# A change to a kernel

A Trainium2 kernel in Tile for eight cores. Each change is traced through the code before it is run; then its result is given, and at the end why.

## The inputs

From the reference program:

~~~python
kernel_name = 'mk_seq_postln_d1_jaxref_r8_5bcde5'
_drawn_inputs = setup_float32
def setup_float32(seed: int=0):
    np.random.seed(seed)
    _w = jnp.asarray
    def _L0_attn_setup():
        import jax, jax.numpy as jnp
        import numpy as np
        HEADS = 64
        DIM_HEAD = 64
        SCALE = DIM_HEAD ** (-0.5)
        EPS = 1e-06
        key = jax.random.key(0)
        ks = jax.random.split(key, 6)
        b, s, dim = (2, 512, 128)
        inner = HEADS * DIM_HEAD
        std = 0.02
        return {'x': jax.random.normal(ks[0], (b, s, dim), dtype=jnp.float32), 'Wq': jax.random.normal(ks[1], (dim, inner), dtype=jnp.float32) * std, 'Wk': jax.random.normal(ks[2], (dim, inner), dtype=jnp.float32) * std, 'Wv': jax.random.normal(ks[3], (dim, inner), dtype=jnp.float32) * std, 'Wo': jax.random.normal(ks[4], (inner, dim), dtype=jnp.float32) * std, 'bo': jnp.zeros((dim,), dtype=jnp.float32)}
    _L0_attn_in = _L0_attn_setup()
    def _L0_ffn_setup():
        import jax, jax.numpy as jnp
        import numpy as np
        BLOCK = 16
        _GRID = jnp.array([0.0, 0.5, 1.0, 1.5, 2.0, 3.0, 4.0, 6.0], dtype=jnp.float32)
        _MID = jnp.array([0.25, 0.75, 1.25, 1.75, 2.5, 3.5, 5.0], dtype=jnp.float32)
        def fp4_quant_dequant(x):
            shape = x.shape
            xb = x.reshape(shape[:-1] + (shape[-1] // BLOCK, BLOCK))
            scale = jnp.max(jnp.abs(xb), axis=-1, keepdims=True) / 6.0
            scale = jnp.maximum(scale, jnp.float32(1e-12))
            xn = xb / scale
            idx = jnp.searchsorted(_MID, jnp.abs(xn))
            q = _GRID[idx] * jnp.sign(xn) * scale
            return q.reshape(shape)
        def fp4_linear(x, w):
            xq = fp4_quant_dequant(x)
            wq = fp4_quant_dequant(w)
            return jnp.einsum('bsk,nk->bsn', xq, wq)
        key = jax.random.key(0)
        k1, k2, k3, k4 = jax.random.split(key, 4)
        H, I = (128, 352)
        x = jax.random.normal(k1, (4, 512, H), dtype=jnp.float32)
        w_gate = jax.random.normal(k2, (I, H), dtype=jnp.float32) * 0.02
        w_up = jax.random.normal(k3, (I, H), dtype=jnp.float32) * 0.02
        w_down = jax.random.normal(k4, (H, I), dtype=jnp.float32) * 0.02
        return {'x': x, 'w_gate': w_gate, 'w_up': w_up, 'w_down': w_down}
    _L0_ffn_in = _L0_ffn_setup()
    _d = {'L0_attn_x': _L0_attn_in['x'], 'L0_attn_Wq': _L0_attn_in['Wq'], 'L0_attn_Wk': _L0_attn_in['Wk'], 'L0_attn_Wv': _L0_attn_in['Wv'], 'L0_attn_Wo': _L0_attn_in['Wo'], 'L0_attn_bo': _L0_attn_in['bo'], 'L0_ffn_w_gate': _L0_ffn_in['w_gate'], 'L0_ffn_w_up': _L0_ffn_in['w_up'], 'L0_ffn_w_down': _L0_ffn_in['w_down']}
    _x0 = _d['L0_attn_x']
    _d['L0_attn_x'] = jax.random.normal(jax.random.fold_in(jax.random.key(0), 1), (32, 256, 128), dtype=_x0.dtype)
    del _x0
    return _d
def setup_float32(seed=0):
    import zlib
    import numpy as np
    out = dict(_drawn_inputs(seed))
    spreads = {'L0_attn_bo': (0.0, 0.1)}
    factors = {'L0_attn_Wk': 5.071, 'L0_ffn_w_gate': 5.777, 'L0_ffn_w_up': 5.683, 'L0_ffn_w_down': 5.703}
    for name, (base, spread) in spreads.items():
        noise = np.random.default_rng([zlib.crc32(name.encode()), seed]).standard_normal(out[name].shape)
        drawn = base * np.exp(spread * noise) if base else spread * noise
        out[name] = jnp.asarray(drawn.astype(out[name].dtype))
    for name, factor in factors.items():
        out[name] = (out[name] * factor).astype(out[name].dtype)
    return out
def setup_inputs():
    return {k: jnp.asarray(v).astype(jnp.bfloat16) for k, v in setup_float32(0).items()}
~~~

## The kernel

This version passes the check below. Parts that the changes do not touch are left out, as marked.

~~~python
# ... lines 1 to 3 stand in the diff
dt = mybir.dt
ACT = mybir.ActivationFunctionType
ALU = mybir.AluOpType
AX = mybir.AxisListType
F32, BF, FH, I32 = dt.float32, dt.bfloat16, dt.float16, dt.int32
NCH = 4
H = 64
GROUPS = [7, 7, 7, 7, 6, 6, 6, 6, 6, 6]
KSLOT = 10
# ... lines 13 to 30 stand in the diff
        self.skip_if = self.allow = self.on_commit = self.on_assign = None
        self.done, self.end, self.eng = False, 0.0, None
# ... lines 33 to 41 stand in the diff
    def lat(a, b):
        if a == b:
            return {"PE": 0.0, "ACT": 0.05, "DVE": 0.13, "POOL": 0.1}[a]
        return 0.2 if a == "PE" else 0.07 if b == "PE" else 0.12
    def schedule(self, res):
        free = {"PE": 0.0, "ACT": 0.0, "DVE": 0.0, "POOL": 0.0}
        tok = {k: [0.0] * n for k, n in res.items()}
        mode = None
        state, cnt = {-1: 0}, {}
        users = {}
        for o in self.ops:
            o.nd = sum(1 for d in o.deps)
            for d in o.deps:
                users.setdefault(id(d), []).append(o)
        ready = []
        out = []
        work = {"PE": 0.0, "ACT": 0.0, "DVE": 0.0, "POOL": 0.0}
        def assign(o):
            ready.append(o)
# ... lines 61 to 67 stand in the diff
        def finish(o):
            o.done = True
            for u in users.get(id(o), ()):
                u.nd -= 1
                if u.nd == 0:
                    assign(u)
        for o in self.ops:
# ... lines 75 to 77 left out
        while left:
# ... lines 79 to 84 left out
            for o in ready:
                need = {}
                for r in o.acq:
                    need[r] = need.get(r, 0) + 1
                if any(len(tok[r]) < n for r, n in need.items()):
                    continue
                tr = max([sorted(tok[r])[n - 1] for r, n in need.items()], default=0.0)
                for eng, dur, fn in o.options:
                    est = max([free[eng], o.t0, tr] + [d.end + self.lat(d.eng, eng) for d in o.deps])
                    sw = 0.0
# ... lines 95 to 101 stand in the diff
            _, est, o, dur, fn = best[eng]
            ready.remove(o)
            for r in o.acq:
                tok[r].remove(min(tok[r]))
            o.eng, o.start, o.end = eng, est, est + dur
            work[eng] -= dur
            if eng == "PE":
                mode = o.mode
# ... lines 110 to 123 left out
                o.end = t
            free[eng] = o.end
            for r in o.rel:
                tok[r].append(o.end + 0.07)
            if o.on_commit:
                o.on_commit(eng)
            out.append((est, len(out), fn))
            finish(o)
# ... lines 132 to 140 stand in the diff
def kernel(tc, ins, outs):
    nc = tc.nc
    ins = {k: v[tuple([slice(None)] * len(v.shape))] for k, v in ins.items()}
    x = ins["L0_attn_x"].flatten_outer_dims()
    out = outs[0][:, :, :].flatten_outer_dims()
    with ExitStack() as st:
        cst = st.enter_context(tc.tile_pool(name="cst", bufs=1))
        big = st.enter_context(tc.tile_pool(name="big", bufs=2))
# ... lines 149 to 176 stand in the diff
        nc.vector.tensor_copy(out=identh[:], in_=ident[:])
# ... lines 178 to 188 stand in the diff
        EN = {DV: nc.vector, PO: nc.gpsimd}
        ST = {}
        def pj(shape, dtype, name, key):
            ST[key] = ps.tile(shape, dtype, name=name, tag="pj", bufs=4)
            return ST[key]
        def xt_pe(c):
# ... lines 195 to 203 stand in the diff
            for k in range(4):
                w = W[wname][:, (h0 + k) * 64:(h0 + k + 1) * 64]
                for s in range(2):
                    nc.tensor.matmul(p[64 * s:64 * s + 64, k], lhsT=w, rhs=xT[:, c, :, 64 * s:64 * s + 64], start=True, stop=True)
        def relu_dve(out, in_):
            nc.vector.tensor_scalar(out=out, in0=in_, scalar1=0.0, scalar2=None, op0=ALU.max)
        def k_dve(c, o):
# ... lines 211 to 213 left out
            dst = ST["accb", c][:, len(KA[c])] if i == len(kd) - 1 else acc[:]
# ... lines 215 to 220 left out
        def k_pe(c, gi, o):
            if ("accb", c) not in ST:
                ST["acc", c] = wrk.tile([128, 4, 128], F32, name="acc", bufs=1)
                ST["accb", c] = wrk.tile([128, KSLOT, 4, 128], FH, name="accb", bufs=1)
            proj("Wk", c, gi * 4, ("K", c, gi))
        NA = {c: 0 for c in range(NCH)}
        KD = {c: [] for c in range(NCH)}
        KA = {c: [] for c in range(NCH)}
# ... lines 229 to 238 left out
        def ks_act(c):
            ST["ks", c] = wrk.tile([128, 1, 128], FH, name="ks")
            nc.scalar.copy(out=ST["ks", c][:, 0], in_=ST["kp", c][:])
        KS, VE, QE, ATP, WOL = {}, {}, {}, {}, {}
        def add_k(c):
            ev = []
            last = None
# ... lines 246 to 253 stand in the diff
                e.allow = lambda eng, c=c: eng == DV or NA[c] < KSLOT - 1
                e.on_assign = lambda eng, c=c: NA.__setitem__(c, NA[c] + (eng == AC))
                ev.append(e)
            prev = None
            for i in range(4):
                prev = g.op([(PE, 0.62, lambda c=c, i=i: ks_pe(c, i, i + 1))], ev + ([prev] if prev else []), T("KS", c, i / 4), mode="C", cols=1150, bon=BON["KS"], acq=["pj"] if i == 0 else [])
            KS[c] = g.op([(AC, 0.16, lambda c=c: ks_act(c))], [prev], T("KS", c, 1), rel=["pj"])
        def v_alloc(c):
            if ("V", c) not in ST:
                ST["V", c] = big.tile([128, 65, 128], FH, name="V")
            return ST["V", c]
        def q_alloc(c):
            if ("Q", c) not in ST:
                ST["Q", c] = big.tile([128, 128, 64], FH, name="Q")
            return ST["Q", c]
        def ksb(c):
            return ST["ks", c][:].to_broadcast([128, 4, 128])
        def add_v(c):
            free = ATP.get(c - 2, [])
# ... lines 273 to 279 stand in the diff
                    nc.scalar.copy(out=v_alloc(c)[:, gi * 4:gi * 4 + 4], in_=ST["V", c, gi][:])
# ... lines 281 to 289 stand in the diff
            free = ATP.get(c - 2, [])
# ... lines 291 to 306 stand in the diff
            for s in range(n):
# ... lines 308 to 325 stand in the diff
                ST["tmp"] = wrk.tile([128, KSLOT, 4, 128], FH, name="accb", bufs=1)[:].rearrange("p a b c -> p (a b c)").bitcast(F32)[:, 0:1792].rearrange("p (m r n j) -> p m r n j", m=2, r=2, n=7)
            ST["at2", c, gi] = ST["tmp"][:, i, :, :n]
            nc.scalar.copy(out=ST["at2", c, gi], in_=ST["at", c, gi][:, :, :n, 0:64])
        TMPN = [0]
        def add_att(c):
            ATP[c] = []
            oe = []
# ... lines 333 to 344 stand in the diff
                    m.acq = ["tmp"]
                    oe[-1] = g.op([(PO, 0.27 * n, lambda c=c, gi=gi: at_o(c, gi, PO, ST["at2", c, gi]))], [m], pr, rel=["tmp"])
            return oe
        def wo_pe(c, b):
            if b == 0:
                if c < 2:
                    y = ps.tile([128, 2, 512], F32, name="y", tag="at", bufs=2)
                    ST["y", c] = [y[:, 0, 0:128], y[:, 1, 0:128]]
                else:
                    ST["y", c] = [pj([128, 128], F32, "yu", ("yu", c, u))[:] for u in range(2)]
            y, O = ST["y", c], ST["O", c]
            for j in range(b * 8, b * 8 + 8):
# ... lines 357 to 369 stand in the diff
            def s3():
                return src().rearrange("p (b k) -> p b k", k=16)
            def o1():
                X["am"] = wrk.tile([128, nb], F32, name="am" + tag)
                nc.vector.tensor_reduce(out=X["am"][:], in_=s3(), axis=AX.X, op=ALU.max, apply_absolute_value=True)
            def o2():
                X["sc"] = wrk.tile([128, nb], F32, name="sc" + tag)
                nc.vector.tensor_scalar(out=X["sc"][:], in0=X["am"][:], scalar1=(1.0 + 2.0 ** -22) / 6.0, scalar2=1e-12, op0=ALU.mult, op1=ALU.max)
            def o3():
                X["rc"] = wrk.tile([128, nb], F32, name="rc" + tag)
                nc.vector.reciprocal(out=X["rc"][:], in_=X["sc"][:])
            def o4(eng):
                X["v"] = wrk.tile([128, n], F32, name="v" + tag, tag="qv", bufs=QB)
                EN[eng].tensor_tensor(out=X["v"][:].rearrange("p (b k) -> p b k", k=16), in0=s3(), in1=X["rc"][:].unsqueeze(2).to_broadcast([128, nb, 16]), op=ALU.mult)
            def o5():
                X["A"] = wrk.tile([128, n], F32, name="A" + tag, tag="qP", bufs=QB)
                nc.scalar.activation(out=X["A"][:], in_=X["v"][:], func=ACT.Abs, scale=2.0 ** 22 - 4.0)
            def o6():
                X["t"] = wrk.tile([128, n], F32, name="t" + tag, tag="qt", bufs=QB)
                nc.vector.scalar_tensor_tensor(out=X["t"][:], in0=X["A"][:], scalar=1.5 * 2.0 ** 22, in1=X["v"][:], op0=ALU.max, op1=ALU.subtract)
            def o7():
                nc.vector.scalar_tensor_tensor(out=X["v"][:], in0=X["A"][:], scalar=1.5 * 2.0 ** 22, in1=X["t"][:], op0=ALU.max, op1=ALU.subtract)
            def o8(eng):
                o = outt()
                EN[eng].tensor_tensor(out=o.rearrange("p (b k) -> p b k", k=16), in0=X["v"][:].rearrange("p (b k) -> p b k", k=16), in1=X["sc"][:].unsqueeze(2).to_broadcast([128, nb, 16]), op=ALU.mult)
# ... lines 395 to 409 stand in the diff
                for t in range(3):
                    nc.tensor.transpose(tp[:, t * 128:(t + 1) * 128], wq8[:, k * 384 + t * 128:k * 384 + (t + 1) * 128], identh[:])
            def d_t():
                tp = pj([128, 3, 128], BF, "tpw", ("tpw", 2))
                for t in range(3):
                    m = 128 if t < 2 else 96
                    nc.tensor.transpose(tp[:m, t], wd8[:, t * 128:t * 128 + m], ident[:])
# ... lines 417 to 426 left out
        def add_ln(X, key, zdep, us, pr, out, deps2=[]):
            n = len(us)
            ops = []
            for u in us:
                def st1(u=u):
                    X["bst", key, u] = wrk.tile([128, 6], F32, name="bst", bufs=4)
                    nc.vector.bn_stats(out=X["bst", key, u][:], in_=X[key][:, u - us[0]])
                def st2(u=u):
                    if ("mv", key) not in X:
                        X["mv", key] = wrk.tile([128, n, 2], F32, name="mv%d" % n, bufs=4)
                    nc.vector.bn_aggr(out=X["mv", key][:, u - us[0]], in_=X["bst", key, u][:])
                a = g.op([(DV, 0.2, st1)], zdep, pr)
                ops.append(g.op([(DV, 0.075, st2)], [a], pr))
            def r1():
                X["rs", key] = wrk.tile([128, n], F32, name="rs%d" % n, bufs=4)
                nc.gpsimd.tensor_scalar(out=X["rs", key][:], in0=X["mv", key][:, :, 1], scalar1=1e-5, scalar2=None, op0=ALU.add)
            def r2():
                nc.gpsimd.tensor_tensor(out=X["rs", key][:], in0=X["rs", key][:], in1=nhalf[:, 0:n], op=ALU.pow)
# ... lines 445 to 457 stand in the diff
            tg = "%d" % n
# ... lines 459 to 477 stand in the diff
                    nc.tensor.transpose(X["tp"][:, u], X["xq"][:, u * 128:(u + 1) * 128], identh[:])
# ... lines 479 to 486 stand in the diff
                    X["ga", u] = pj([128, 352], F32, "ga", ("ga", c, u))
                    X["up", u] = pj([128, 352], F32, "up", ("up", c, u))
                    for nm, w in (("ga", "g"), ("up", "u")):
                        nc.tensor.matmul(X[nm, u][:], lhsT=X["xqT"][:, u - u0], rhs=WT[w][:, 0:352], start=True, stop=True)
                def si(u=u):
                    X["sg", u] = wrk.tile([128, 352], F32, name="sg", bufs=1)
                    nc.scalar.activation(out=X["sg", u][:], in_=X["ga", u][:], func=ACT.Silu)
                def hh(u=u):
                    if "h" not in X:
# ... lines 496 to 508 stand in the diff
                    for t in range(3):
                        m = 128 if t < 2 else 96
                        nc.tensor.transpose(X["tph"][:m, t, u], X["hq"][:, u, t * 128:t * 128 + m], ident[:])
            def t4():
                X["hqT"] = wrk.tile([128, 3, n, 128], BF, name="hqT" + tg, tag="hqT", bufs=HB)
# ... lines 514 to 520 stand in the diff
                    for t in range(3):
                        m = 128 if t < 2 else 96
                        nc.tensor.matmul(X["dn"][:, u], lhsT=X["hqT"][:m, t, u], rhs=WT["d"][:m, t], start=t == 0, stop=t == 2)
            def z2():
# ... lines 525 to 532 stand in the diff
        for c in range(NCH):
# ... lines 534 to 556 stand in the diff
~~~

## The check

Each version is built for the chip and then run in the instruction-level simulator with its race detector on. The run must end, and the outputs must be finite and agree with the reference within bounds. A version can fail by a data race, a semaphore race, a deadlock, NaN or inf, wrong values, a read of memory that it has not written, or a refusal by the build. The simulator fills memory that was never written with NaN and refuses most reads of bytes that still belong to an earlier tile. Tile gives a tile its slot at its first write; tiles of one tag take their slots in the order in which the code first writes them, while other ready work may be reordered; a deadlock over slots is found when the kernel is built.

## Change 1, to the kernel above

~~~diff
--- before.py
+++ after.py
@@ -1,3 +1,4 @@
+import struct
 from contextlib import ExitStack
 import concourse.bass as bass
 from concourse import masks, mybir
@@ -13,18 +14,24 @@
 QB = 1
 HB = 1
 UNIT = 0.265
-PERIOD = 25.0
-BIAS = 0.5
-PRW = 0.03
+PERIOD = 28.5
+BIAS = {'K': [-1.01, -0.66, 0.91, 1.96], 'V': [-0.49, 0.72, 0.14, 0.3], 'Q': [2.63, 0.69, 1.82, 2.53], 'M': [0.52, 2.39, 4.03, 1.23], 'F': [-0.08, 0.01, 2.71, -1.6]}
+PRW = 0.031
+STARVE = 0.163
+LA = 0.011
 TICK = 3.4133
-SWP = 0.3
-BON = {"K": 0.0, "KS": 0.0, "V": 0.0, "Q": 0.0, "A": 0.6, "W": 0.2, "F": 0.6, "WQ": 0.0}
+SWP = 0.161
+BON = {'K': -0.09, 'KS': -0.28, 'V': 0.03, 'Q': 0.14, 'A': 0.81, 'W': 0.19, 'F': 0.62, 'WQ': 0.19}
+BASE = {'K': -1.11, 'KS': -0.55, 'V': 0.12, 'Q': 0.19, 'A': 1.51, 'W': 2.32, 'F': 3.05, 'WQ': 0.56}
+SPAN = {'K': 1.11, 'KS': 0.09, 'V': 0.69, 'Q': 1.07, 'A': 0.86, 'W': 0.02, 'F': 1.01, 'WQ': 0.48}
+EPS = 8e-6 / 64
+def bf16(v):
+    b = struct.unpack("<I", struct.pack("<f", v))[0]
+    return struct.unpack("<f", struct.pack("<I", (b + 0x8000) & 0xFFFF0000))[0]
 def T(kind, c, f):
-    base = {"K": -0.9, "KS": -0.3, "V": 0.0, "Q": 0.1, "A": 1.0, "W": 1.95, "F": 2.2, "WQ": 0.9}[kind]
-    span = {"K": 0.5, "KS": 0.1, "V": 0.8, "Q": 0.85, "A": 0.9, "W": 0.3, "F": 1.0, "WQ": 0.6}[kind]
-    return (c + base + span * f) * PERIOD
+    return (c + BASE[kind] + SPAN[kind] * f) * PERIOD
 def DMA_T(nm, g):
-    return {"Wk": 12.6, "Wv": 15.8, "Wq": 19.0}[nm] + 0.8 * (g // 4)
+    return {"Wk": 12.0 if g < 4 else 13.4, "Wv": 17.2, "Wq": 20.2}[nm] + 0.8 * (g // 4)
 class Op:
     def __init__(self, options, deps, pr, mode, acq, rel, t0):
         self.options, self.deps, self.pr, self.mode, self.acq, self.rel, self.t0 = options, list(deps), pr, mode, list(acq), list(rel), t0
@@ -33,9 +40,9 @@
 class Graph:
     def __init__(self):
         self.ops = []
-    def op(self, options, deps, pr, mode=None, acq=(), rel=(), t0=0.0, cols=0, bon=0.0):
+    def op(self, options, deps, pr, mode=None, acq=(), rel=(), t0=0.0, cols=0, bon=0.0, cons=None, bias=0.0):
         o = Op(options, deps, pr, mode, acq, rel, t0)
-        o.cols, o.bon = cols, bon
+        o.cols, o.bon, o.cons, o.bias = cols, bon, cons, bias
         self.ops.append(o)
         return o
     @staticmethod
@@ -61,7 +68,8 @@
             if o.skip_if and o.skip_if():
                 return
             cand = [p for p in o.options if not o.allow or o.allow(p[0])]
-            o.options = [min(cand, key=lambda p: free[p[0]] + work[p[0]] + p[1] + (BIAS if p[0] == "DVE" and len(cand) > 1 else 0.0))]
+            now = max([d.end for d in o.deps], default=0.0)
+            o.options = [min(cand, key=lambda p: max(now, free[p[0]]) + work[p[0]] + p[1] + (o.bias if p[0] == "DVE" else 0.0))]
             work[o.options[0][0]] += o.options[0][1]
             if o.on_assign:
                 o.on_assign(o.options[0][0])
@@ -95,7 +103,7 @@
                     if eng == "PE":
                         sw = 0.17 if mode and o.mode != mode else 0.0
                         est = max(est, free[eng] + sw)
-                    key = self.key(eng, o, est, sw, free)
+                    key = self.key(eng, o, est, sw, free, work)
                     if eng not in best or key < best[eng][0]:
                         best[eng] = (key, est, o, dur, fn)
             eng = min(best, key=lambda e: best[e][1])
@@ -132,9 +140,12 @@
             left -= 1
         self.free = free
         return [fn for _, _, fn in sorted(out, key=lambda e: e[:2])]
-    def key(self, eng, o, est, sw, free):
+    def key(self, eng, o, est, sw, free, work):
         if eng == "PE":
-            return (est + (SWP if sw else 0.0) + PRW * o.pr - o.bon, o.pr)
+            starve = 0.0
+            if o.cons:
+                starve = max(0.0, min(1.0, (est + o.cons[1] - free[o.cons[0]] - work[o.cons[0]]) / 0.5)) * STARVE
+            return (est + (SWP if sw else 0.0) + PRW * o.pr - o.bon - starve, o.pr)
         return (max(est, free[eng] + 0.1), o.pr)
 def input_shard_spec():
     return {"L0_attn_x": (("core_a", "core_b", "hbm"), None, None)}
@@ -149,28 +160,41 @@
         wrk = st.enter_context(tc.tile_pool(name="wrk", bufs=2))
         ps = st.enter_context(tc.tile_pool(name="ps", bufs=1, space=bass.MemoryType.PSUM))
         xn = cst.tile([128, NCH, 2, 128], BF, name="xn")
-        nc.sync.dma_start(out=xn[:], in_=x.rearrange("(c p u) d -> p c u d", p=128, u=2))
+        xr = cst.tile([128, 2, 128], BF, name="xr")
+        xv = x[0:768, :].rearrange("(c p u) d -> p c u d", p=128, u=2)
+        wst = big.tile([128, 64, 2, 64], FH, name="O", bufs=2)
+        wsf = wst[:].rearrange("p a b c -> p (a b c)")
+        wraw, wq8, wd8 = wsf[:, 0:1120].bitcast(BF), wsf[:, 1120:1888], wsf[:, 1888:2240].bitcast(BF)
+        W = {nm: cst.tile([128, 4096], BF, name=nm) for nm in ("Wk", "Wv", "Wq")}
+        nc.sync.dma_start(out=xn[:, 0], in_=xv[:, 0])
+        def wload(nm, s):
+            nc.sync.dma_start(out=W[nm][:, s * 1024:(s + 1) * 1024], in_=ins["L0_attn_" + nm][:, s * 1024:(s + 1) * 1024])
+        wload("Wk", 0)
         bo_b = cst.tile([128, 128], BF, name="bo_b")
-        nc.scalar.dma_start(out=bo_b[:], in_=ins["L0_attn_bo"].unsqueeze(0).to_broadcast([128, 128]))
-        W = {}
-        for nm in ("Wk", "Wv", "Wq"):
-            W[nm] = cst.tile([128, 4096], BF, name=nm)
-            for s in range(4):
-                nc.sync.dma_start(out=W[nm][:, s * 1024:(s + 1) * 1024], in_=ins["L0_attn_" + nm][:, s * 1024:(s + 1) * 1024])
+        nc.scalar.dma_start(out=xn[:, 1:3], in_=xv[:, 1:3])
+        for k, nm in enumerate(("L0_ffn_w_gate", "L0_ffn_w_up")):
+            v = wraw[:, k * 384:(k + 1) * 384].rearrange("p (t d) -> p t d", d=128)
+            nc.scalar.dma_start(out=v[:, 0:2], in_=ins[nm][0:256, :].rearrange("(t p) d -> p t d", p=128))
+            nc.scalar.dma_start(out=v[0:96, 2], in_=ins[nm][256:352, :])
+        nc.scalar.dma_start(out=wraw[:, 768:1120], in_=ins["L0_ffn_w_down"][:, :])
+        for s in range(1, 4):
+            wload("Wk", s)
+        for s in range(4):
+            wload("Wv", s)
+        for s in range(4):
+            wload("Wq", s)
+        x3 = x[768:1024, :].rearrange("(h u r s) d -> r h s u d", h=2, u=2, r=2)
+        for r in range(2):
+            for h in range(2):
+                nc.sync.dma_start(out=xn[64 * r + 32 * h:64 * r + 32 * h + 32, 3], in_=x3[r, h])
+        nc.sync.dma_start(out=xr[:], in_=x[768:1024, :].rearrange("(h q) d -> q h d", q=128))
+        nc.sync.dma_start(out=bo_b[:], in_=ins["L0_attn_bo"].unsqueeze(0).to_broadcast([128, 128]))
         Wo2 = cst.tile([128, 64, 128], BF, name="Wo2")
         wo = ins["L0_attn_Wo"].rearrange("(i j) n -> i j n", i=64)
         nc.sync.dma_start(out=Wo2[0:64], in_=wo)
         nc.sync.dma_start(out=Wo2[64:128], in_=wo)
-        wst = big.tile([128, 64, 2, 64], FH, name="O", bufs=2)
-        wsf = wst[:].rearrange("p a b c -> p (a b c)")
-        wraw, wq8, wd8 = wsf[:, 0:1120].bitcast(BF), wsf[:, 1120:1888], wsf[:, 1888:2240].bitcast(BF)
         nc.gpsimd.memset(wraw[96:128, 256:384], 0.0)
         nc.gpsimd.memset(wraw[96:128, 640:768], 0.0)
-        for k, nm in enumerate(("L0_ffn_w_gate", "L0_ffn_w_up")):
-            v = wraw[:, k * 384:(k + 1) * 384].rearrange("p (t d) -> p t d", d=128)
-            nc.sync.dma_start(out=v[:, 0:2], in_=ins[nm][0:256, :].rearrange("(t p) d -> p t d", p=128))
-            nc.sync.dma_start(out=v[0:96, 2], in_=ins[nm][256:352, :])
-        nc.sync.dma_start(out=wraw[:, 768:1120], in_=ins["L0_ffn_w_down"][:, :])
         ident = cst.tile([128, 128], BF, name="ident")
         masks.make_identity(nc, ident[:])
         identh = cst.tile([128, 128], FH, name="identh")
@@ -178,11 +202,24 @@
         ident64 = cst.tile([128, 128], FH, name="ident64")
         nc.vector.tensor_scalar(out=ident64[:], in0=ident[:], scalar1=1.0 / 64, scalar2=None, op0=ALU.mult)
         xb = cst.tile([128, NCH, 2, 128], F32, name="xb")
-        nc.gpsimd.tensor_tensor(out=xb[:], in0=xn[:], in1=bo_b[:].unsqueeze(1).unsqueeze(1).to_broadcast([128, NCH, 2, 128]), op=ALU.add)
+        bob = bo_b[:].unsqueeze(1)
+        def xb_lo():
+            nc.gpsimd.tensor_tensor(out=xb[:, 0:3], in0=xn[:, 0:3], in1=bob.unsqueeze(1).to_broadcast([128, 3, 2, 128]), op=ALU.add)
+        def xb_hi():
+            nc.gpsimd.tensor_tensor(out=xb[:, 3], in0=xr[:], in1=bob.to_broadcast([128, 2, 128]), op=ALU.add)
+        e1 = cst.tile([128, 64], BF, name="e1")
+        nc.gpsimd.memset(e1[:], 1.0)
+        e2 = cst.tile([128, 8], BF, name="e2")
+        ehi = bf16(EPS / 32)
+        for p in (0, 64):
+            nc.gpsimd.memset(e2[p:p + 32], ehi)
+            nc.gpsimd.memset(e2[p + 32:p + 64], EPS / 32 - ehi)
+        zero2 = cst.tile([128, 2], F32, name="zero2")
+        nc.gpsimd.memset(zero2[:], 0.0)
         nhalf = cst.tile([128, 2], F32, name="nhalf")
         nc.gpsimd.memset(nhalf[:], -0.5)
         xT = cst.tile([128, NCH, 2, 128], BF, name="xT")
-        ores = [cst.tile([128, 2, 128], BF, name=f"ores{c}") for c in range(NCH)]
+        ores = [cst.tile([128, 2 if c < NCH - 1 else 1, 128], BF, name=f"ores{c}") for c in range(NCH + 1)]
         WT = {"g": cst.tile([128, 384], FH, name="WgT"), "u": cst.tile([128, 384], FH, name="WuT"), "d": cst.tile([128, 3, 128], BF, name="WdT")}
         g = Graph()
         PE, AC, DV, PO = "PE", "ACT", "DVE", "POOL"
@@ -195,9 +232,16 @@
             tp = pj([128, 2, 128], BF, "tp", ("tp", c))
             for u in range(2):
                 nc.tensor.transpose(tp[:, u], xn[:, c, u], ident[:])
+        wup = wsf[:, 4096:4608].bitcast(BF)
+        nc.vector.memset(wup, 0.0)
+        def warm():
+            p = pj([128, 512], F32, "pw", "pw")
+            for k in range(9):
+                nc.tensor.matmul(p[:], lhsT=wup[:, 0:128], rhs=wup, start=True, stop=True)
+        g.op([(PE, 3.9, warm)], [], -1.0, mode="A", cols=4608, t0=8.9)
         XT = []
         for c in range(NCH):
-            o = g.op([(PE, 0.22, lambda c=c: xt_pe(c))], [], c * 0.1, mode="A", cols=256, acq=["pj"], t0=11.4)
+            o = g.op([(PE, 0.22, lambda c=c: xt_pe(c))], [], c * 0.1, mode="A", cols=256, acq=["pj"], t0=11.2 + (0.9 if c in (1, 2) else 13.0 if c == 3 else 0.0))
             XT.append(g.op([(AC, 0.27, lambda c=c: nc.scalar.copy(out=xT[:, c], in_=ST["tp", c][:]))], [o], c * 0.1, rel=["pj"]))
         def proj(wname, c, h0, key):
             p = pj([128, 4, 128], F32, "pj", key)
@@ -246,8 +290,8 @@
             for gi in range(16):
                 pr = T("K", c, gi / 16)
                 deps = [XT[c]] + ([KS[c - 1]] if c else [])
-                o = g.op([(PE, UNIT, lambda c=c, gi=gi: k_pe(c, gi, None))], deps, pr, mode="B", cols=512, acq=["pj"], t0=DMA_T("Wk", gi), bon=BON["K"])
-                e = g.op([], [o], pr, rel=["pj"])
+                o = g.op([(PE, UNIT, lambda c=c, gi=gi: k_pe(c, gi, None))], deps, pr, mode="B", cols=512, acq=["pj"], t0=DMA_T("Wk", gi), bon=BON["K"], cons=("ACT", LA))
+                e = g.op([], [o], pr, rel=["pj"], bias=BIAS["K"][c])
                 e.g = gi
                 e.options = [(AC, 0.478, lambda c=c, e=e: k_act(c, e)), (DV, 0.602, lambda c=c, e=e: k_dve(c, e))]
                 e.on_commit = lambda eng, c=c, e=e: (KA if eng == AC else KD)[c].append(e)
@@ -273,7 +317,7 @@
             VE[c] = [g.op([(AC, 0.2, lambda c=c: nc.scalar.copy(out=v_alloc(c)[:, 64:65], in_=ST["ks", c][:])), (PO, 0.35, lambda c=c: nc.gpsimd.tensor_copy(out=v_alloc(c)[:, 64:65], in_=ST["ks", c][:]))], [KS[c]] + free, T("V", c, 0))]
             for gi in range(16):
                 pr = T("V", c, gi / 16)
-                o = g.op([(PE, UNIT, lambda c=c, gi=gi: proj("Wv", c, gi * 4, ("V", c, gi)))], [XT[c]] + free, pr, mode="B", cols=512, acq=["pj"], t0=DMA_T("Wv", gi), bon=BON["V"])
+                o = g.op([(PE, UNIT, lambda c=c, gi=gi: proj("Wv", c, gi * 4, ("V", c, gi)))], [XT[c]] + free, pr, mode="B", cols=512, acq=["pj"], t0=DMA_T("Wv", gi), bon=BON["V"], cons=("ACT", LA))
                 def v_dve(c=c, gi=gi):
                     nc.vector.tensor_tensor(out=v_alloc(c)[:, gi * 4:gi * 4 + 4], in0=ST["V", c, gi][:], in1=ksb(c), op=ALU.mult)
                 def v_act(c=c, gi=gi):
@@ -281,9 +325,9 @@
                 def v_mul(eng, c=c, gi=gi):
                     vs = v_alloc(c)[:, gi * 4:gi * 4 + 4]
                     EN[eng].tensor_tensor(out=vs, in0=vs, in1=ksb(c), op=ALU.mult)
-                e = g.op([(AC, 0.478, v_act), (DV, 0.602, v_dve)], [o], pr, rel=["pj"])
+                e = g.op([(AC, 0.478, v_act), (DV, 0.602, v_dve)], [o], pr, rel=["pj"], bias=BIAS["V"][c])
                 e.allow = lambda eng, c=c: eng == AC or KS[c].done
-                m = g.op([(PO, 1.107, lambda f=v_mul: f(PO)), (DV, 0.34, lambda f=v_mul: f(DV))], [e, KS[c]], pr)
+                m = g.op([(PO, 1.107, lambda f=v_mul: f(PO)), (DV, 0.34, lambda f=v_mul: f(DV))], [e, KS[c]], pr, bias=BIAS["M"][c])
                 m.skip_if = lambda e=e: e.eng == DV
                 VE[c].append(m)
         def add_q(c):
@@ -291,16 +335,17 @@
             QE[c] = []
             for gi in range(16):
                 pr = T("Q", c, gi / 16)
-                o = g.op([(PE, UNIT, lambda c=c, gi=gi: proj("Wq", c, gi * 4, ("Q", c, gi)))], [XT[c]] + free, pr, mode="B", cols=512, acq=["pj"], t0=DMA_T("Wq", gi), bon=BON["Q"])
+                o = g.op([(PE, UNIT, lambda c=c, gi=gi: proj("Wq", c, gi * 4, ("Q", c, gi)))], [XT[c]] + free, pr, mode="B", cols=512, acq=["pj"], t0=DMA_T("Wq", gi), bon=BON["Q"], cons=("ACT", LA))
                 def dst(c=c, gi=gi):
                     return q_alloc(c)[:, :, gi * 4:(gi + 1) * 4].rearrange("p t h -> p h t")
-                QE[c].append(g.op([(AC, 0.478, lambda d=dst, c=c, gi=gi: nc.scalar.activation(out=d(), in_=ST["Q", c, gi][:], func=ACT.Relu)), (DV, 0.602, lambda d=dst, c=c, gi=gi: relu_dve(d(), ST["Q", c, gi][:]))], [o], pr, rel=["pj"]))
-        ATT = [(0, 7), (7, 7), (14, 7), (21, 7), (28, 6), (34, 6), (40, 6), (46, 6), (52, 6), (58, 6)]
+                QE[c].append(g.op([(AC, 0.478, lambda d=dst, c=c, gi=gi: nc.scalar.activation(out=d(), in_=ST["Q", c, gi][:], func=ACT.Relu)), (DV, 0.602, lambda d=dst, c=c, gi=gi: relu_dve(d(), ST["Q", c, gi][:]))], [o], pr, rel=["pj"], bias=BIAS["Q"][c]))
+        ATT = [[(0, 7), (7, 7), (14, 7), (21, 7), (28, 6), (34, 6), (40, 6), (46, 6), (52, 6), (58, 6)],
+               [(0, 7), (7, 7), (14, 6), (20, 6), (26, 6), (32, 7), (39, 7), (46, 6), (52, 6), (58, 6)]]
         def at_pe(c, gi):
             if ("O", c) not in ST:
                 ST["O", c] = big.tile([128, 64, 2, 64], FH, name="O", bufs=2)
             Q, V = ST["Q", c], ST["V", c]
-            s0, n = ATT[gi]
+            s0, n = ATT[c == NCH - 1][gi]
             at = ps.tile([128, 2, 512], F32, name="at", tag="at", bufs=2)
             a4 = at[:, :, 0:455].rearrange("p r (n j) -> p r n j", j=65)
             ST["at", c, gi] = a4
@@ -308,18 +353,19 @@
                 for r in range(2):
                     for u in range(2):
                         tk = u * 64 + s0 + s
-                        nc.tensor.matmul(a4[64 * u:64 * u + 64, r, s], lhsT=Q[64 * r:64 * r + 64, tk], rhs=V[64 * r:64 * r + 64, :, tk], start=True, stop=True)
+                        nc.tensor.matmul(a4[64 * u:64 * u + 64, r, s], lhsT=Q[64 * r:64 * r + 64, tk], rhs=V[64 * r:64 * r + 64, :, tk], start=s == 0, stop=False, skip_group_check=True)
+            for r in range(2):
+                for u in range(2):
+                    nc.tensor.matmul(a4[64 * u:64 * u + 64, r, 0:n, 64], lhsT=e1[64 * r:64 * r + 64], rhs=e2[64 * r:64 * r + 64, 0:n], start=False, stop=True, skip_group_check=True)
         def at_n1(c, gi):
-            n = ATT[gi][1]
+            n = ATT[c == NCH - 1][gi][1]
             ST["rc", c, gi] = wrk.tile([128, 2, 7], F32, name="nrm", bufs=4)[:, :, :n]
-            nc.vector.tensor_scalar(out=ST["rc", c, gi], in0=ST["at", c, gi][:, :, :n, 64], scalar1=8e-6 / 64, scalar2=None, op0=ALU.add)
-        def at_n2(c, gi):
-            nc.vector.reciprocal(out=ST["rc", c, gi], in_=ST["rc", c, gi])
+            nc.vector.reciprocal(out=ST["rc", c, gi], in_=ST["at", c, gi][:, :, :n, 64])
         def at_o(c, gi, eng, src):
-            s0, n = ATT[gi]
+            s0, n = ATT[c == NCH - 1][gi]
             EN[eng].tensor_tensor(out=ST["O", c][:].rearrange("p j r s -> p r s j")[:, :, s0:s0 + n, :], in0=src, in1=ST["rc", c, gi].unsqueeze(3).to_broadcast([128, 2, n, 64]), op=ALU.mult)
         def at_cp(c, gi):
-            n = ATT[gi][1]
+            n = ATT[c == NCH - 1][gi][1]
             i = TMPN[0] % 2
             TMPN[0] += 1
             if "tmp" not in ST:
@@ -333,12 +379,11 @@
             ofree = WOL.get(c - 2, []) + (wres if c == 1 else [])
             for gi in range(10):
                 pr = T("A", c, gi / 10)
-                n = ATT[gi][1]
-                o = g.op([(PE, 0.035 * n + 0.03, lambda c=c, gi=gi: at_pe(c, gi))], VE[c] + QE[c] + ofree, pr, mode="C", cols=65 * n, bon=BON["A"], acq=["at"])
+                n = ATT[c == NCH - 1][gi][1]
+                o = g.op([(PE, 0.035 * n + 0.06, lambda c=c, gi=gi: at_pe(c, gi))], VE[c] + QE[c] + ofree, pr, mode="C", cols=65 * n + 60, bon=BON["A"], cons=("DVE", LA), acq=["at"])
                 ATP[c].append(o)
-                a1 = g.op([(DV, 0.08, lambda c=c, gi=gi: at_n1(c, gi))], [o], pr)
-                a2 = g.op([(DV, 0.16, lambda c=c, gi=gi: at_n2(c, gi))], [a1], pr)
-                m = g.op([(DV, 0.145 * n, lambda c=c, gi=gi: at_o(c, gi, DV, ST["at", c, gi][:, :, :ATT[gi][1], 0:64]))], [a2], pr, rel=["at"])
+                a2 = g.op([(DV, 0.16, lambda c=c, gi=gi: at_n1(c, gi))], [o], pr)
+                m = g.op([(DV, 0.145 * n, lambda c=c, gi=gi: at_o(c, gi, DV, ST["at", c, gi][:, :, :ATT[c == NCH - 1][gi][1], 0:64]))], [a2], pr, rel=["at"])
                 oe.append(m)
                 if c == NCH - 1 and gi % 3 == 2:
                     m.options = [(AC, 0.12 * n, lambda c=c, gi=gi: at_cp(c, gi))]
@@ -357,13 +402,28 @@
                 for r in range(2):
                     for u in range(2):
                         nc.tensor.matmul(y[u][64 * r:64 * r + 64], lhsT=O[64 * u:64 * u + 64, j, r], rhs=Wo2[64 * u:64 * u + 64, j], start=j == 0, stop=j == 63)
+        def wo_half(h, b):
+            c = NCH - 1
+            if b == 0:
+                ST["y3", h] = [pj([128, 128], F32, "yu", ("yu", c, h, u))[:] for u in range(2)]
+            y, O = ST["y3", h], ST["O", c]
+            for j in range(b * 8, b * 8 + 8):
+                for r in range(2):
+                    for u in range(2):
+                        q = 64 * u + 32 * r
+                        nc.tensor.matmul(y[u][q:q + 32], lhsT=O[64 * u:64 * u + 64, j, r, 32 * h:32 * h + 32], rhs=Wo2[64 * u:64 * u + 64, j], start=j == 0, stop=j == 63)
+        def add_wo_half(h, oe):
+            prev = None
+            for b in range(8):
+                prev = g.op([(PE, 0.56, lambda b=b: wo_half(h, b))], (oe[5 * h:5 * h + 5] if b == 0 else [prev]), T("W", NCH - 1, (b - 4 * (1 - h)) / 8), mode="D", acq=["pj", "pj"] if b == 0 else [], t0=27.7, cols=1024, bon=BON["W"])
+            return prev
         def add_wo(c, oe):
             prev = None
             for b in range(8):
                 prev = g.op([(PE, 0.56, lambda c=c, b=b: wo_pe(c, b))], (oe if b == 0 else [prev]), T("W", c, b / 8), mode="C", acq=(["at"] if c < 2 else ["pj", "pj"]) if b == 0 else [], t0=27.7, cols=1024, bon=BON["W"])
             WOL[c] = [prev]
             return prev
-        def add_quant(tag, n, src, outt, deps, prs, t0=0.0):
+        def add_quant(tag, n, src, outt, deps, prs, t0=0.0, bias=0.0):
             nb = n // 16
             c1 = n / 960.0
             X = {}
@@ -395,15 +455,17 @@
             p1 = g.op([(DV, c1 + 0.06, o1)], deps, prs, t0=t0)
             p2 = g.op([(DV, 0.08, o2)], [p1], prs)
             p3 = g.op([(DV, 0.07 + nb * 0.0063, o3)], [p2], prs)
-            p4 = g.op([(PO, 0.1 + n * 0.00173, lambda: o4(PO)), (DV, c1 + 0.06, lambda: o4(DV))], [p3], prs, acq=["q"])
+            p4 = g.op([(PO, 0.1 + n * 0.00173, lambda: o4(PO)), (DV, c1 + 0.06, lambda: o4(DV))], [p3], prs, acq=["q"], bias=bias)
             p5 = g.op([(AC, n / 1200.0 + 0.1, o5)], [p4], prs)
             p6 = g.op([(DV, c1 + 0.06, o6)], [p5], prs)
             p7 = g.op([(DV, c1 + 0.06, o7)], [p6], prs)
-            return g.op([(PO, 0.1 + n * 0.00173, lambda: o8(PO)), (DV, c1 + 0.06, lambda: o8(DV))], [p7], prs, rel=["q"])
+            p8 = g.op([(PO, 0.1 + n * 0.00173, lambda: o8(PO)), (DV, c1 + 0.06, lambda: o8(DV))], [p7], prs, rel=["q"], bias=bias)
+            p8.v_op = p4
+            return p8
         def add_weights():
             qs = []
             for k, (k0, k1, o) in enumerate(((0, 384, wq8[:, 0:384]), (384, 768, wq8[:, 384:768]), (768, 1120, wd8[:]))):
-                qs.append(add_quant("w%d" % (k // 2), k1 - k0, lambda k0=k0, k1=k1: wraw[:, k0:k1], lambda o=o: o, [], T("WQ", 0, k / 3), t0=29.0))
+                qs.append(add_quant("w%d" % (k // 2), k1 - k0, lambda k0=k0, k1=k1: wraw[:, k0:k1], lambda o=o: o, [], T("WQ", 0, k / 3), t0=14.0))
             res = []
             def gu_t(k):
                 tp = pj([128, 384], FH, "tpw", ("tpw", k))
@@ -445,13 +507,27 @@
             r = g.op([(PO, 0.18, r1)], ops, pr)
             r = g.op([(PO, 0.36 * n, r2)], [r], pr)
             res = []
+            nm = r
+            if n == 2:
+                def r3():
+                    X["nm", key] = wrk.tile([128, n], F32, name="nm%d" % n, bufs=2)
+                    nc.gpsimd.tensor_tensor(out=X["nm", key][:], in0=X["mv", key][:, :, 0], in1=X["rs", key][:], op=ALU.mult)
+                    nc.gpsimd.tensor_tensor(out=X["nm", key][:], in0=zero2[:], in1=X["nm", key][:], op=ALU.subtract)
+                nm = g.op([(PO, 0.25, r3)], [r], pr)
             for u in us:
                 def ap(u=u):
                     i = u - us[0]
                     nc.vector.tensor_scalar(out=out(u), in0=X[key][:, i], scalar1=X["mv", key][:, i, 0:1], scalar2=X["rs", key][:, i:i + 1], op0=ALU.subtract, op1=ALU.mult)
-                res.append(g.op([(DV, 0.256, ap)], [r], pr))
+                def aa(u=u):
+                    i = u - us[0]
+                    nc.scalar.activation(out=out(u), in_=X[key][:, i], func=ACT.Identity, scale=X["rs", key][:, i:i + 1], bias=X["nm", key][:, i:i + 1])
+                res.append(g.op([(DV, 0.256, ap)] if n == 1 else [(AC, 0.2, aa)], [nm], pr))
             return res
-        def add_ffn(c, wo_last, wres, us, k):
+        PV = {}
+        def wait(ops, key, n=0):
+            for o in ops:
+                o.deps += PV.get((key, n), [])
+        def add_ffn(c, wo_last, wres, us, k, half=None):
             n = len(us)
             X = {}
             u0 = us[0]
@@ -459,19 +535,27 @@
             pr = lambda i: T("F", c, (i + 0.5 * k) / 10)
             def z_dve():
                 X["z"] = wrk.tile([128, n, 128], F32, name="z" + tg, bufs=3 - n)
+                if half is not None:
+                    for u in range(2):
+                        q = slice(64 * u, 64 * u + 64)
+                        nc.vector.tensor_tensor(out=X["z"][q, 0], in0=ST["y3", half][u][q], in1=xb[q, c, half], op=ALU.add)
+                    return
                 for u in us:
                     nc.vector.tensor_tensor(out=X["z"][:, u - u0], in0=ST["y", c][u], in1=xb[:, c, u], op=ALU.add)
-            z = g.op([(DV, 0.2 * n, z_dve)], [wo_last], pr(0), rel=(["at"] if c < 2 else ["pj"] * n))
+            z = g.op([(DV, 0.4, z_dve)], [wo_last] + xbo, pr(0), rel=(["at"] if c < 2 else ["pj"] * 2))
             def x1a(u):
                 if "x1" not in X:
                     X["x1"] = wrk.tile([128, n, 128], F32, name="x1" + tg)
                 return X["x1"][:, u - u0]
+            if n == 2:
+                wait([z], "z", n)
             x1 = add_ln(X, "z", [z], us, pr(1), x1a)
+            PV["z", n] = x1
             def xqa():
                 if "xq" not in X:
                     X["xq"] = wrk.tile([128, n * 128], FH, name="xq" + tg, bufs=3 - n)
                 return X["xq"][:]
-            xq = add_quant("x" + tg, n * 128, lambda: X["x1"][:].rearrange("p u d -> p (u d)"), xqa, x1, pr(2))
+            xq = add_quant("x" + tg, n * 128, lambda: X["x1"][:].rearrange("p u d -> p (u d)"), xqa, x1, pr(2), bias=BIAS["F"][c])
             def t1():
                 X["tp"] = pj([128, n, 128], FH, "tpx", ("tpx", c, k))
                 for u in range(n):
@@ -479,8 +563,14 @@
             def t2():
                 X["xqT"] = wrk.tile([128, n, 128], FH, name="xqT" + tg, bufs=3 - n)
                 nc.scalar.copy(out=X["xqT"][:], in_=X["tp"][:])
+            if n == 2:
+                wait([xq], "xq", n)
             o = g.op([(PE, 0.1 * n, t1)], [xq], pr(3), mode="A", cols=128 * n, bon=BON["F"], acq=["pj"])
+            PV["xq", n] = [o]
             o = g.op([(AC, 0.06 + 0.1 * n, t2)], [o], pr(3), rel=["pj"])
+            if n == 2:
+                wait([o], "xqT", n)
+            PV["xqT", n] = gus = []
             hs = []
             for u in us:
                 def gu(u=u):
@@ -496,13 +586,17 @@
                         X["h"] = wrk.tile([128, n, 352], F32, name="h" + tg, tag="h", bufs=HB)
                     nc.vector.tensor_tensor(out=X["h"][:, u - u0], in0=X["up", u][:], in1=X["sg", u][:], op=ALU.mult)
                 a = g.op([(PE, 0.36, gu)], [o] + wres, pr(4), mode="A", cols=704, bon=BON["F"], acq=["pj", "pj"])
+                gus.append(a)
                 b = g.op([(AC, 0.35, si)], [a], pr(4), rel=["pj"], acq=["sg"])
                 hs.append(g.op([(DV, 0.44, hh)], [b], pr(4), rel=["pj", "sg"]))
+            wait(hs, "h")
             def hqa():
                 if "hq" not in X:
                     X["hq"] = wrk.tile([128, n, 352], BF, name="hq" + tg, tag="hq", bufs=HB)
                 return X["hq"][:].rearrange("p u d -> p (u d)")
-            hq = add_quant("h" + tg, n * 352, lambda: X["h"][:].rearrange("p u d -> p (u d)"), hqa, hs, pr(5))
+            hq = add_quant("h" + tg, n * 352, lambda: X["h"][:].rearrange("p u d -> p (u d)"), hqa, hs, pr(5), bias=BIAS["F"][c])
+            PV["h", 0] = [hq.v_op]
+            wait([hq], "hq")
             def t3():
                 X["tph"] = pj([128, 3, n, 128], BF, "tph", ("tph", c, k))
                 for u in range(n):
@@ -514,7 +608,9 @@
                 nc.scalar.copy(out=X["hqT"][:, 0:2], in_=X["tph"][:, 0:2])
                 nc.scalar.copy(out=X["hqT"][:96, 2], in_=X["tph"][:96, 2])
             o = g.op([(PE, 0.22 * n, t3)], [hq], pr(7), mode="A", cols=384 * n, bon=BON["F"], acq=["pj"])
+            PV["hq", 0] = [o]
             o = g.op([(AC, 0.12 + 0.31 * n, t4)], [o], pr(7), rel=["pj"])
+            wait([o], "hqT")
             def dn():
                 X["dn"] = pj([128, n, 128], F32, "dn", ("dn", c, k))
                 for u in range(n):
@@ -525,8 +621,12 @@
                 X["z2"] = wrk.tile([128, n, 128], F32, name="z2" + tg, bufs=3 - n)
                 nc.vector.tensor_tensor(out=X["z2"][:], in0=X["dn"][:], in1=X["x1"][:], op=ALU.add)
             o = g.op([(PE, 0.24 * n, dn)], [o], pr(8), mode="A", cols=384 * n, bon=BON["F"], acq=["pj"])
+            PV["hqT", 0] = [o]
             o = g.op([(DV, 0.07 + 0.135 * n, z2)], [o], pr(8), rel=["pj"])
-            add_ln(X, "z2", [o], us, pr(9), lambda u: ores[c][:, u])
+            if n == 2:
+                wait([o], "z2", n)
+            PV["z2", n] = add_ln(X, "z2", [o], us, pr(9), (lambda u: ores[c][:, u]) if half is None else (lambda u: ores[c + half][:, 0]))
+        xbo = [g.op([(PO, 1.7, xb_lo)], [], 28.0, t0=24.0), g.op([(PO, 0.6, xb_hi)], [], 60.0, t0=24.0)]
         for c in range(NCH):
             add_k(c)
         wres = add_weights()
@@ -534,23 +634,23 @@
             add_v(c)
             add_q(c)
             oe = add_att(c)
-            wl = add_wo(c, oe)
             if c < NCH - 1:
-                add_ffn(c, wl, wres, [0, 1], 0)
+                add_ffn(c, add_wo(c, oe), wres, [0, 1], 0)
             else:
-                add_ffn(c, wl, wres, [0], 0)
-                add_ffn(c, wl, wres, [1], 1)
+                for h in range(2):
+                    add_ffn(c, add_wo_half(h, oe), wres, [0], 1.5 * h, half=h)
         order = g.schedule({"pj": 4, "at": 2, "q": QB, "sg": 1, "tmp": 2})
         E = mybir.EngineType
         with tc.manual_schedule(engines={E.PE, E.Activation, E.DVE, E.Pool}):
             for fn in order:
                 fn()
-        every = [cst.tile([128, 8, 256], BF, name=f"every{c}") for c in range(NCH)]
-        with tc.collective(replica_groups=[list(range(8))], shared_outs=[e[:] for e in every], sems=NCH) as cc:
-            for c in range(NCH):
+        every = [cst.tile([128, 8, o.shape[1] * 128], BF, name=f"every{i}") for i, o in enumerate(ores)]
+        with tc.collective(replica_groups=[list(range(8))], shared_outs=[e[:] for e in every], sems=NCH + 1) as cc:
+            for c in range(NCH + 1):
                 cc.remote_dma_broadcast_einops(every[c][:], ores[c][:].rearrange("p u d -> p (u d)"), remote_sem=cc.sems[c], repeat="R p f -> S p R f")
-            for c in range(NCH):
+            for c in range(NCH + 1):
                 cc.wait_inc(cc.sems[c], 16, acquire=[every[c][:]])
         ov = out.rearrange("(r c p u) d -> c p r (u d)", r=8, c=NCH, p=128)
-        for c in range(NCH):
-            (nc.sync if c % 2 else nc.scalar).dma_start(out=ov[c], in_=every[c][:])
+        oh = out.rearrange("(r t q) d -> t q r d", r=8, q=128)
+        for c in range(NCH + 1):
+            (nc.sync if c % 2 else nc.scalar).dma_start(out=ov[c] if c < NCH - 1 else oh[3 + c], in_=every[c][:])
~~~

### Trace

1. The hunks in order.
 - Constants, `BIAS`, `BASE`, `SPAN`, scheduler `assign` and `key`: order and engine choice only; `EPS` and `bf16` serve `e2`.
 - Loads: `xn` in pieces, with chunk 3 permuted; `xr`; `wst` moved up; queues changed.
 - `xb` becomes two POOL ops; `e1`, `e2`, `zero2` are new; `ores` has five tiles.
 - `warm` on `wup`, a slice of `wst`.
 - `at_pe`: one start per bank region plus an epsilon matmul; `at_n2` is removed.
 - `ATT` has two lists; `wo_half` is new.
 - `add_ln` gets an ACT apply with `nm`; `add_ffn` gets `half` and `PV` waits.
 - Collective: five tiles and five semaphores, with new output views.

2. Scheduler. Does every op carry the new fields? `op` sets `o.cols, o.bon, o.cons, o.bias`, `key` gains `work`, and its one call passes it. `BIAS[...][c]` has four entries for c = 0..3. K on ACT stays bounded by `NA[c] < KSLOT - 1`: at most 9 of 16, so at least 7 go to DVE, and accb index `len(KA[c])` is at most 9 of 10 slots. The new biases cannot overrun it.

3. Loads. `xv` covers rows 0..767, c = 3. `x3[r, h]` is [32, 2, 128], landing at partition 64r+32h: 0, 32, 64, 96, so all of `xn[:, 3]` is written. Partition 64r+32h+s, unit u, holds token 128h+64u+32r+s. `xr[q, h]` is token 128h+q. `wraw` DMAs fill rows 0..95 of the third block and the memsets fill 96..127. Nothing is left unwritten.

4. `warm`. `wup` is FH columns 4096..4607, beyond `wd8`'s end at 2240, zeroed by DVE before any graph op is emitted. The [128,512] F32 result fills one 2 KiB bank. It takes no "pj" token; could the pool run short? It is emitted at t0 8.9, ahead of XT at 11.2, nobody reads it, and its slot frees when its own matmuls end, which wait on nothing later. No cycle there.

5. `at_pe` bits. For s=0, (r,u) starts in bank r, partitions 64u..64u+63. The Trainium skill on PSUM says a first matmul clears the bank's bits only over the quadrants it writes, so r0u1 leaves r0u0's bits alone. For s=1..n-1, start is False on columns 65s..65s+64 with clear bits: overwrite. Last, the epsilon matmul lands on column 64 of each n, where bits are set, so it adds. Its sum is 32·ehi + 32·(EPS/32 − ehi) = EPS, up to rounding of the small remainder; the old code added 8e-6/64, the same number. `e2[..., 0:n]` has n ≤ 7 of 8, and all four 32-row blocks are written. Bank r is written only from rows 64r, so two row tiles never share a bank. `at_n1` then takes the reciprocal of PSUM directly; the epsilon is already present.

6. Stop flags. Only column 64 sees stop=True, and `skip_group_check=True` is passed; stop has no observable effect on hardware. The handling of that flag is not printed.

7. `ATT[1]`. Starts 0,7,14,20,26 end at 32; 32,39,46,52,58 end at 64. So `oe[0:5]` covers slots 0..31 and `oe[5:10]` the rest, matching `oe[5 * h:5 * h + 5]`. `at_cp` at gi = 2, 5, 8 uses n from the same list.

8. `wo_half`. Output partitions q = 64u+32r: 0, 32, 64, 96, 32 wide, K = 64 from row 64u. Is that legal? Outputs 32 wide that start at multiples of 32 are legal column tiles. `y[u]` is its own bank, so each bank has one row tile. The two r groups start at j=0 in different quadrants, hence independent. Slot 32h+s, r, u goes to partition 64u+32r+s, which is the token minus 128h, equal to `xb[q, c, half]`. `z_dve` reads only the written half of each `y[u]` and writes both halves of z. Tokens: acquire 2, release 2.

9. `xb` readers. `z` depends on `[wo_last] + xbo`, and `xbo` is assigned before any `add_ffn` call. Broadcast shapes [128,3,2,128] and [128,2,128] match.

10. `add_ln` on ACT. `nm = 0 − mean·rs`, each [128,2] F32, then Identity(z·rs + nm): the same value as before. For n=1 the DVE form stays. `nm2` has two buffers and its reader is the very next op.

11. `PV` and slots. Do tags with one buffer block in a cycle? For n=2, z, xq, xqT and z2 have `bufs=3 - n` = 1, and each writer waits for the previous reader: x1, t1, the `gus` list (filled before the next call reads it), and the last LN. h, hq and hqT share buffers across n and are keyed 0. For n=1 there are two buffers for two halves. `hh` waits on the previous `v_op` while holding "sg"; if half 1's `si` ran before half 0's, half 0 would need that same "sg". Is that reachable? Half 1 needs `oe[5:10]` and eight later Wo ops, and its priority is later by 1.5·0.5/10 of a span on top of that, so half 0's `si` should come first. This rests on the model times, as no edge enforces it.

12. Collective. Tiles are 3×[128,8,256] and 2×[128,8,128], the same bytes as before. `ores[c + half]` gives 3 and 4. `oh[6]` is rows 768..895 and `oh[7]` is 896..1023 of each core, agreeing with token 128h+q. `sems=NCH + 1` and both loops run five times; each semaphore is waited on separately.

13. Space. Growth is `xr` 512 B, `e1` 128 B and a few small tiles: under 1 KiB.

14. Weighing. No certain fault was found. The riskiest new access is the shared-start accumulation in `at_pe`, closed by `start=s == 0` on each bank and quadrant pair. Remaining doubt is a slot deadlock from emitted order, or a builder check on 64×32 tiles. The forecast is a pass.

Verdict before the run: it passes the check (chance of passing: 79 in 100).

### Result

The version passed the check.

## Why change 1 passed

A near version deadlocked:

~~~text
concourse.bass_interp.DeadlockException: Deadlock detected!
Tile h1_5560 (needed by I-5561, InstTensorTensor from kernel.py::572) is waiting for a slot of tag 'h' of pool 'wrk' (bufs=1); all of that tag's slots are held by h1_5538.
If the tiles on a line above must be live at the same time, raise bufs= for their tag or give some of them another tag.
Core 0, ins I-5563, InstTensorReduce from kernel.py::434 deadlocked waiting for instruction I-5561, InstTensorTensor from kernel.py::572 to complete in instruction I-5563
Core 0, ins I-5565, InstTensorScalarPtr from kernel.py::449 deadlocked waiting for instruction I-5563, InstTensorReduce from kernel.py::434 to start in instruction I-5565
[cut]
~~~

From that version to this one (the hunks that bear on the fault; 4 others are left out):

~~~diff
--- before.py
+++ after.py
@@ -460,5 +460,7 @@
             p6 = g.op([(DV, c1 + 0.06, o6)], [p5], prs)
             p7 = g.op([(DV, c1 + 0.06, o7)], [p6], prs)
-            return g.op([(PO, 0.1 + n * 0.00173, lambda: o8(PO)), (DV, c1 + 0.06, lambda: o8(DV))], [p7], prs, rel=["q"], bias=bias)
+            p8 = g.op([(PO, 0.1 + n * 0.00173, lambda: o8(PO)), (DV, c1 + 0.06, lambda: o8(DV))], [p7], prs, rel=["q"], bias=bias)
+            p8.v_op = p4
+            return p8
         def add_weights():
             qs = []
@@ -522,4 +524,8 @@
                 res.append(g.op([(DV, 0.256, ap)] if n == 1 else [(AC, 0.2, aa)], [nm], pr))
             return res
+        PV = {}
+        def wait(ops, key, n=0):
+            for o in ops:
+                o.deps += PV.get((key, n), [])
         def add_ffn(c, wo_last, wres, us, k, half=None):
             n = len(us)
@@ -572,6 +587,8 @@
                     nc.vector.tensor_tensor(out=X["h"][:, u - u0], in0=X["up", u][:], in1=X["sg", u][:], op=ALU.mult)
                 a = g.op([(PE, 0.36, gu)], [o] + wres, pr(4), mode="A", cols=704, bon=BON["F"], acq=["pj", "pj"])
+                gus.append(a)
                 b = g.op([(AC, 0.35, si)], [a], pr(4), rel=["pj"], acq=["sg"])
                 hs.append(g.op([(DV, 0.44, hh)], [b], pr(4), rel=["pj", "sg"]))
+            wait(hs, "h")
             def hqa():
                 if "hq" not in X:
@@ -579,4 +596,6 @@
                 return X["hq"][:].rearrange("p u d -> p (u d)")
             hq = add_quant("h" + tg, n * 352, lambda: X["h"][:].rearrange("p u d -> p (u d)"), hqa, hs, pr(5), bias=BIAS["F"][c])
+            PV["h", 0] = [hq.v_op]
+            wait([hq], "hq")
             def t3():
                 X["tph"] = pj([128, 3, n, 128], BF, "tph", ("tph", c, k))
~~~

The most fragile place is tag "h": `tag="h", bufs=HB` with `HB = 1`, shared by the FFN passes. The rule, from the message and the stated check, is that a tile takes its slot at its first write. So `hh` of a new pass must not be emitted on DVE ahead of a last read of the previous h there, in `o1` or `o4`, or ahead of DVE work that such a read still needs. The schedule fixes each engine's order and its resources do not count this slot.

In the near version nothing tied `hh` to those reads. Its message shows h1_5560's first write, I-5561, waiting for h1_5538's slot, with TensorReduce I-5563 and then I-5565, at the position of `o6`, stuck behind it. The message is cut. Likely the `o4` still owed to h1_5538 could not come until blocked DVE work had run, for instance an `o6` of the quantisation then holding "q"; that link is not shown.

The differing lines supply the order: `p8.v_op = p4`, `PV["h", 0] = [hq.v_op]` and `wait(hs, "h")`, which appends through `o.deps += PV.get((key, n), [])`. Since p4 follows p1 through p2 and p3, both reads of the earlier h precede the next `hh`. The key has n = 0, so passes of one and two units are chained alike.

On a chip. No chip run of this version is shown, and a pass in the simulator leaves that open.

The trace in hindsight. The forecast was right. Step 11 decided it: it asked whether one-buffer tags can cycle and closed h with the wait on `v_op`, the edge the near version lacks. Step 10 is false in "its reader is the very next op": for n = 2 two `aa` ops read nm, one per unit. Its "the same value as before" holds only up to rounding, since z·rs − mean·rs is not rounded as (z − mean)·rs is. Step 14 put the `at_pe` accumulation first, while the near run failed on a slot. The pass settles, for this order, the "sg" doubt of step 11 (no edge orders the two `si`), and the doubts over `skip_group_check=True` and the 64×32 tiles. Steps 6 and 11 rested on the handling of that flag and on model times. Step 2 left the unprinted K lines unexamined.

To carry over. When a hand-ordered schedule runs several passes through a tag with one buffer whose slot its resources do not count, check that the next pass's first write depends on every last reader of the previous tile, including readers on another engine.
